# A change to a kernel

A Trainium2 kernel in raw Bass. Each change is traced through the code before it is run; then its result is given, and at the end why.

## The inputs

From the reference program:

~~~python
kernel_name = 'mk_xattn_seq_d1_seqx_r8_8bf6b4'
~~~

The reference program's inputs, by name, type and shape:

~~~text
x: float32 [8, 256, 256]
ctx_2048: float32 [8, 1601, 256]
mask_BxS2_bf1: bool [8, 1601]
L0_xattn_Wq: float32 [256, 256]
L0_xattn_Wk: float32 [256, 256]
L0_xattn_Wv: float32 [256, 256]
L0_xattn_Wo: float32 [256, 256]
L0_xattn_ln_gamma: float32 [256]
L0_xattn_ln_beta: float32 [256]
L0_xattn_gate: float32 [1]
~~~

## The kernel

This version passes the check below. Parts that the changes do not touch are left out, as marked.

~~~python
import struct
from contextlib import ExitStack
import numpy as np
import concourse.bass as bass
from concourse import mybir
ALU = mybir.AluOpType
ACT = mybir.ActivationFunctionType
AX = mybir.AxisListType
F32 = mybir.dt.float32
BF16 = mybir.dt.bfloat16
U8 = mybir.dt.uint8
F32R = mybir.dt.float32r
P = 128
B, T, S, D = 8, 256, 1601, 256
HEADS, HD = 16, 16
SCALE = HD ** -0.5
EPS = 1e-5
MASKED = -1e30
TC = T // P
DC = D // P
SC = -(-S // P)
SPAD = SC * P
SLAST = S - (SC - 1) * P
QUAD = 4
QUADS = HEADS // QUAD
STEPS = QUADS * SC
PARTS = 2
NEGS = 2
BLOCK = 32
TILE = P // 2
PAIRS = HEADS // 2
NEG_ROW = 2 * HD
MASK_ROW = NEG_ROW + NEGS
LOW_ROW = MASK_ROW + 1
ALL_ROWS = LOW_ROW + HD
K_ROWS = ((0, 0), (HD, 0), (LOW_ROW, 1))
Q_ROWS = ((0, 0), (HD, 1), (LOW_ROW, 0))
PIECES = 4
S_EVEN = S + S % 2
CUTS = [min(2 * -(-S_EVEN * p // (2 * PIECES)), S) for p in range(PIECES + 1)]
FIND = 512
BIG = S // FIND
TAIL = S - BIG * FIND
TAIL_EVEN = TAIL + TAIL % 2
BIG_FINDS = QUAD * TC * BIG
FINDS = BIG_FINDS + 2
LINKS = 4
PROBS = 4
WHOLE = 3
DMA = 16
AUDIO_DMAS = -(-SC // 4)
KHALF = 2
LEAD = 18
SEARCHES = sorted(
    ((SC * q - LEAD + n * SC // FINDS) % STEPS, q, n, (SC * q - LEAD + n * SC // FINDS < 0) * 1)
    for q in range(QUADS) for n in range(FINDS)
)
SEARCHES.sort(key=lambda f: (f[0], f[3], f[1], f[2]))
LAST_SEARCH = max(s for s, q, n, d in SEARCHES if q == QUADS - 1 and d == 0)
SIDES = {
    1: "XT0 XT1", 3: "O3- QT0", 5: "XT2 XT3", 7: "A0- XT4", 9: "XT5 QP0", 11: "QP1 ", 13: "XT6 K0",
    15: "K1", 17: "O0 K2", 19: "K3", 21: "F0-", 23: "F1-",
    25: "V0 V1", 27: "V2 V3", 29: "O1 V4", 31: "V5 V6", 33: "V7", 35: "V8", 37: "V9",
    39: "K4", 41: "K5", 43: "O2 K6", 45: "K7", 47: "V10", 49: "V11", 51: "V12",
}
def batch_ahead(name):
    if name.endswith("-"):
        return -1
    return 0 if name in ("O0", "O1", "O2", "", "", "") else 1
UNITS = [(step, name.strip("-").rstrip("0123456789"), int(name.strip("-").lstrip("XTKVQPOAFM")), batch_ahead(name))
         for step, names in sorted(SIDES.items()) for name in names.split()]
FIRST_ORDER = "QT0 QP0 QP1 XT0 XT1 XT2 XT3 XT4 XT5 XT6 K0 V0 V1 K1 V2 V3 K2 K3 V4 V5 V6 V7 V8 K4 K5 K6 K7 V9 V10 V11 V12".split()
FIRST_AT = {f"{u[1]}{u[2]}": at for at, u in enumerate(UNITS) if u[3] == 1}
FIRST_UNITS = [FIRST_AT[name] for name in FIRST_ORDER]
PER = {k: sum(u[1] == k for u in UNITS) for k in {u[1] for u in UNITS}}
FIRST_GROUPS = ((0, 4), (4, 8), (8, SC))
SECOND_DMAS = -(-SC // 2)
STATS_FROM = 20
EPS_STEP = STATS_FROM + SC + 1
REFINE_STEP = EPS_STEP + 2
MIXES = {}
for k in range(STEPS):
    straddles = k % 2 == 1 and k % SC == 0
    MIXES.setdefault((k - k % 2 + (4 if straddles else 2)) % STEPS, []).append(k)
MIXED_COPY = {2 * -(-SC * (q + 1) // 2) % STEPS: q for q in range(QUADS)}
FREE_STEP = LAST_SEARCH + 1
LAST_QUAD = SC * (QUADS - 1)
LAST_MIXES = {}
for k in range(STEPS):
    if k < FREE_STEP or k == LAST_QUAD - 1:
        at = k + (2 if k > 0 and k % SC == 0 else 1)
    elif k < LAST_QUAD:
        at = min(k + 2 + (LAST_QUAD - k) % 2, LAST_QUAD)
    else:
        at = min(k + 2 + (k - LAST_QUAD + 1) % 2, STEPS)
    LAST_MIXES.setdefault(at % STEPS, []).append(k)
LAST_MIXED_COPY = {SC * (q + 1) % STEPS: q for q in range(QUADS)}
def mixes(b, k):
    if k == 0:
        return [(b - 1, step) for step in (LAST_MIXES if b == B else MIXES)[k] if 0 <= b - 1 < B]
    return [(b, step) for step in (LAST_MIXES if b == B - 1 else MIXES).get(k, ()) if 0 <= b < B]
def mixed_copy(b, k):
    if k == 0:
        return (b - 1, QUADS - 1) if 0 <= b - 1 < B else None
    q = (LAST_MIXED_COPY if b == B - 1 else MIXED_COPY).get(k)
    return (b, q) if q is not None and 0 <= b < B else None
SCORE_BANKS, FOUND_BANKS, SIDE_BANKS = 2, 3, 2
HALVES = 2 * STEPS
def score_place(b, at):
    if b < B - 1 or at < 2 * FREE_STEP:
        return at % SCORE_BANKS
    return (at - 2 * FREE_STEP) % (SCORE_BANKS + FOUND_BANKS)
def last_score(b, at):
    for back in range(1, HALVES):
        n = at - back
        if score_place(b if n >= 0 else b - 1, n % HALVES) == score_place(b, at):
            return n
    return None
PE_ORDER = "fAfBf"
PAIR_DMAS = (2 + 2 * len(K_ROWS), 2 * len(K_ROWS))
Q_DMAS = 2 * len(Q_ROWS)
def first_slot(at):
    return FIRST_UNITS.index(at) % (SIDE_BANKS + SCORE_BANKS)
def last_first_unit(slot, at=None):
    before = FIRST_UNITS if at is None else FIRST_UNITS[:FIRST_UNITS.index(at)]
    return [first for first in before if first_slot(first) == slot][-1:]
def last_use(entries, at, banks, b):
    for back in range(0, 2):
        for n in range(at - 1 if back == 0 else len(entries) - 1, -1, -1):
            if n % banks == at % banks and 0 <= b - back + entries[n][3] < B:
                return n, -back
    return None
def xattn_kernel(nc, x, ctx, mask, wq, wk, wv, wo, gamma, beta, gate, out):
    with ExitStack() as stack:
        def sb(name, shape, dt=F32):
            return stack.enter_context(nc.sbuf_tensor(name, shape, dt))
        def ps(name, shape, dt=F32):
            return stack.enter_context(nc.psum_tensor(name, shape, dt))
        def sem(name):
            return stack.enter_context(nc.semaphore(name))
        q_scratch = nc.dram_tensor("q_scratch", (PARTS, KHALF, P, T), F32, kind="Internal").ap()
        neg_scratch = nc.dram_tensor("neg_scratch", (QUADS, BLOCK, P), F32, kind="Internal").ap()
        bias_scratch = nc.dram_tensor("bias_scratch", (B, SPAD), F32, kind="Internal").ap()
        scores = ps("scores", [P, SCORE_BANKS, 2 * T])
        found = ps("found", [P, FOUND_BANKS, 512])
        mixed = ps("mixed", [P, 512])
        sides = ps("sides", [P, SIDE_BANKS, 512])
# ... lines 148 to 217 left out
        rstd_ready = sem("rstd_ready")
        normed = sem("normed")
        audio_high = sem("audio_high")
        v_mask = sem("v_mask")
        audio_in = [sem(f"audio_in{g}") for g in range(AUDIO_DMAS)]
        second_in = [sem(f"second_in{g}") for g in range(SECOND_DMAS)]
# ... lines 224 to 243 left out
        def wait(eng, semaphore, value):
            if value <= 0:
                return
            eng.wait_ge(semaphore, value)
        def wait_pair(eng, pair, times):
            eng.wait_ge(pair_in[pair], DMA * PAIR_DMAS[pair % 2] * times)
        def wait_quad(eng, q, times):
            for pair in (2 * q, 2 * q + 1):
                wait_pair(eng, pair, times)
        def exists(b):
            return 0 <= b < B
        def run_batches(eng, body):
            for b in range(-1, B + 1):
                body(b)
        def side_units(b, k):
            return [(u[1], u[2], b + u[3], at) for at, u in enumerate(UNITS)
                    if u[0] == k and b >= 0 and 0 <= b + u[3] < B]
        def first_unit(name):
            kind = name.rstrip("0123456789")
            return kind, int(name[len(kind):]), 0, FIRST_AT[name]
        def second_audio(g):
            if g < PROBS:
                return probs[:, g, DC * D:DC * D + 2 * D].rearrange("p (c d) -> p c d", d=D)
            return (residual, result, attn)[g - PROBS][:, :, :]
        def raw_audio(n, c):
            return second_audio(c // 2)[:, c % 2, :] if n == 1 else audio[:, c, :]
        def audio_loaded(n, c):
            return (second_in[c // 2], DMA) if n == 1 else (audio_in[c // 4], DMA * (n if n > 1 else 1))
        def groups_of(n):
            if n == 0:
                return [(m, lo, hi) for m, (lo, hi) in enumerate(FIRST_GROUPS)]
            return [(len(FIRST_GROUPS) + n - 1, 0, SC)]
        def is_first(n, at):
            return n == 0 and UNITS[at][3] == 1
        def side_bank(at, n):
            if not is_first(n, at):
                return sides[:, at % SIDE_BANKS, :]
            slot = first_slot(at)
            return sides[:, slot, :] if slot < SIDE_BANKS else scores[:, slot - SIDE_BANKS, :]
        def searches(b, k):
            return [(b + d, q, n, at) for at, (s, q, n, d) in enumerate(SEARCHES)
                    if s == k and 0 <= b + d < B]
        def find_of(n):
            if n >= BIG_FINDS:
                return 1 - n % 2, 0, BIG
            par, piece, c, pair = 1 - n % 2, n // 2 % BIG, n // (2 * BIG) % TC, n // (2 * BIG * TC)
            return 2 * pair + par, c, piece
        def row_tiles(b, k):
            found_first = [find_of(n)[0] % 2 for _, _, n, _ in searches(b, k)][:1] or [1]
            return (1 - found_first[0], found_first[0])
        def score_bank(b, at):
            place = score_place(b, at)
            return scores[:, place, :] if place < SCORE_BANKS else found[:, place - SCORE_BANKS, :]
        def parts_of_k(n, half):
            return k_first if n == 0 and half == 1 else k_parts
        def audio_places(index):
            group, i = divmod(index, DC)
            whole = audio_t[:, index % WHOLE, :]
            if index < PER["XT"] - 1:
                return whole, (slice(0, P), i, slice(4 * P * group, 4 * P * (group + 1)))
            return (whole[:, 0:DC * SLAST].rearrange("p (i s) -> p i s", i=DC),
                    (slice(0, P), slice(0, DC), slice(P * (SC - 1), S)))
        def split_audio(engine, index):
            whole, where = audio_places(index)
            engine.tensor_tensor(audio_lo[where], whole, audio_hi[where].bitcast(F32),
                                 ALU.subtract).then_inc(audio_low, 1)
        def project(out, stationary, moving):
            products = [(i, a, b) for i in range(DC) for a, b in ((0, 0), (0, 1), (1, 0))]
            for at, (i, a, b) in enumerate(products):
                mm = nc.tensor.matmul(out, stationary(a, i), moving(b, i),
                                      start=(at == 0), stop=(at == len(products) - 1))
            return mm
        def weight_bank(n):
            return (found[:, 1, :], found[:, 2, :], scores[:, 0, :], found[:, 0, :])[n]
        def normalise(engine, n, c):
            rows = P if c < SC - 1 else SLAST
            engine.tensor_scalar(audio[0:rows, c, :], raw_audio(n, c)[0:rows], mean_var[0:rows, c, 0:1],
                                 rstd[0:rows, c:c + 1],
                                 ALU.subtract, ALU.mult).then_inc(normed, 1)
        block = stack.enter_context(nc.Block())
        def load_audio(sp, b, groups=range(AUDIO_DMAS)):
            wait(sp, full["XT"], PER["XT"] * b)
            for g in groups:
                if g < AUDIO_DMAS - 1:
                    sp.dma_start(audio[:, 4 * g:4 * g + 4, :],
                                 ctx[b, 4 * P * g:4 * P * (g + 1), :].rearrange("(c p) d -> p c d", p=P))\
                      .then_inc(audio_in[g], DMA)
                else:
                    sp.dma_start(audio[0:SLAST, SC - 1, :], ctx[b, (SC - 1) * P:S, :])\
                      .then_inc(audio_in[g], DMA)
        def load_second(sp):
            for g in range(SECOND_DMAS):
                if g < SECOND_DMAS - 1:
                    sp.dma_start(second_audio(g), ctx[1, 2 * P * g:2 * P * (g + 1), :].rearrange("(c p) d -> p c d", p=P))\
                      .then_inc(second_in[g], DMA)
                else:
                    sp.dma_start(second_audio(g)[0:SLAST, 0, :], ctx[1, (SC - 1) * P:S, :]).then_inc(second_in[g], DMA)
        def load_text(sp, b):
            wait(sp, full["QT"], b)
            sp.dma_start(text[:, :, :], x[b].rearrange("(c p) d -> p c d", p=P)).then_inc(text_in, DMA)
        @block.sync
        def _(sp):
            def load_weight(n):
                sp.dma_start(w_in[:, n], (wk, wv, wq, wo)[n].rearrange("(c p) d -> p c d", p=P))\
                  .then_inc(w_loaded[n], DMA)
            sp.dma_start(mask_u8[:, :], mask).then_inc(mask_in, DMA)
            load_audio(sp, 0, [0])
            load_weight(2)
            load_text(sp, 0)
            load_audio(sp, 0, range(1, AUDIO_DMAS))
            for n in (0, 1):
                load_weight(n)
            load_weight(3)
            load_second(sp)
            sp.wait_ge(bias_ready, 1)
            sp.dma_start(bias_scratch, bias).then_inc(bias_stored, DMA)
            def load_q(n):
# ... lines 361 to 367 left out
                if n == 0:
                    sp.wait_ge(pool_ready, 1)
                for par in range(2):
                    for row, part in Q_ROWS:
                        first = TILE * par + row
                        sp.dma_start(q_rows[first:first + HD, n % 2].bitcast(F32),
                                     q_scratch[part].rearrange("h (s j d) t -> j d (h s) t", j=2, d=HD)[par])\
                          .then_inc(q_in, DMA)
            def load_k(n, q):
                wait(sp, k_low, PER["K"] * n + PIECES * (q // 2 + 1))
                wait(sp, scores_full, HALVES * (n - 1) + 2 * SC * (q + 1))
                if n == 0:
                    sp.wait_ge(ones_ready, q + 1)
                for par in range(2):
                    row = TILE * par + MASK_ROW
                    sp.dma_start(k_rows[row:row + 1, 2 * q:2 * q + 2, :].bitcast(F32),
                                 bias_scratch[n:n + 1, :].unsqueeze(1).broadcast_to([1, 2, SPAD]))\
                      .then_inc(pair_in[2 * q], DMA)
                for j in range(QUAD):
                    frm = P // 2 * (q % 2) + HD * j
                    for row, part in K_ROWS:
                        first = TILE * (j % 2) + row
                        sp.dma_start(k_rows[first:first + HD, 2 * q + j // 2, 0:S].bitcast(F32),
                                     parts_of_k(n, q // 2)[frm:frm + HD, part, 0:S].bitcast(F32))\
                          .then_inc(pair_in[2 * q + j // 2], DMA)
            def load_neg(n, q):
                sp.wait_ge(max_turned, QUADS * n + q + 1)
                wait(sp, neg_in[q], 2 * DMA * n)
                sp.dma_start(neg_scratch[q].rearrange("r (i t) -> i r t", i=P // BLOCK), neg_turned[:, :])                  .then_inc(neg_stored[q], DMA)
                sp.wait_ge(neg_stored[q], DMA * (n + 1))
                rows = neg_scratch[q].rearrange("(p a s) t -> a p (s t)", a=2, s=2 * TC)
                for par in range(2):
                    row = TILE * par + NEG_ROW
                    sp.dma_start(q_rows[row:row + NEGS, n % 2, 2 * q:2 * q + 2, :].bitcast(F32)
                                   .rearrange("p h t -> p (h t)"), rows[par, 0:NEGS]).then_inc(neg_in[q], DMA)
            sp.wait_ge(bias_stored, DMA)
            def body(b):
# ... lines 405 to 426 left out
                if b == 0:
                    sp.wait_ge(normed, 2 * SC)
                if exists(b):
                    wait(sp, taken["F"], PER["F"] * b)
# ... lines 431 to 442 left out
        def _(pe):
            pe.wait_ge(ident_ready, 1)
            def transpose_weight(n):
                pe.wait_ge(w_loaded[n], DMA)
                for i in range(DC):
                    for o in range(DC):
                        mm = nc.tensor.transpose(weight_bank(n)[:, D * i + P * o:D * i + P * (o + 1)],
                                                 w_in[:, n, o, P * i:P * (i + 1)], ident[:, :])
                mm.then_inc(full["W"], 1)
            def transpose_mask():
                pe.wait_ge(mask_f_ready, 1)
                for c in range(SC):
                    mm = nc.tensor.transpose(found[:, 0, B * c:B * (c + 1)], mask_f[:, P * c:P * (c + 1)],
                                             ident[0:B, 0:B])
                mm.then_inc(full["MT"], 1)
            def free_first(at):
                _, kind, index, _ = UNITS[at]
                pe.wait_ge(k_low if kind == "K" else taken[kind], index + 1)
            def free_side(b, at):
# ... lines 462 to 467 left out
                if b == 0 and (last is None or last[1] < 0):
                    for first in last_first_unit(at % SIDE_BANKS):
                        free_first(first)
                elif last is not None:
                    _, kind, index, d = UNITS[last[0]]
                    pe.wait_ge(taken[kind], PER[kind] * (b + last[1] + d - (kind == "K")) + index + 1)
            def unit(kind, index, n, at):
# ... lines 475 to 494 left out
                elif kind == "XT":
                    if index < PER["XT"] - 1:
                        group, i = divmod(index, DC)
                        pe.wait_ge(normed, SC * n + 4 * group + 4)
                        for c in range(4):
                            mm = nc.tensor.transpose(side[:, P * c:P * (c + 1)],
                                                     audio[:, 4 * group + c, P * i:P * (i + 1)], ident[:, :])
                    else:
                        pe.wait_ge(normed, SC * (n + 1))
                        for i in range(DC):
                            mm = nc.tensor.transpose(side[:, P * i:P * i + SLAST],
# ... lines 506 to 538 left out
            def score(b, k, half):
# ... lines 540 to 546 left out
                if b == 0 and at < SCORE_BANKS:
                    for first in last_first_unit(SIDE_BANKS + at):
                        free_first(first)
                if c == 0 and half == 0:
                    pe.wait_ge(neg_in[q], 2 * DMA * (b + 1))
                first = TILE * row_tiles(b, k)[half]
                for j in range(2):
                    mm = nc.tensor.matmul(score_bank(b, at)[:, T * j:T * (j + 1)],
                                          k_rows[first:first + ALL_ROWS, 2 * q + j, P * c:P * (c + 1)],
                                          q_rows[first:first + ALL_ROWS, b % 2, 2 * q + j, :],
                                          start=True, stop=True)
                mm.then_inc(scores_full, 1)
            def find(b, body_b, q, n, at):
# ... lines 560 to 571 left out
                j, c, piece = find_of(n)
                first = TILE * (j % 2)
                rows = slice(first, first + ALL_ROWS)
                bank = found[:, at % FOUND_BANKS, :]
                if piece < BIG:
                    pair = 2 * q + j // 2
# ... lines 578 to 585 left out
                                              start=True, stop=True)
                mm.then_inc(found_full, 1)
            def mix(b, k):
                q, c = divmod(k, SC)
                pe.wait_ge(probs_ready, HALVES * b + 2 * k + 2)
                if c == 0:
                    wait(pe, mixed_taken, QUADS * b + q)
                if q == 0:
                    pe.wait_ge(taken["V"], SC * b + c + 1)
                if q == 0 and c == 0:
                    pe.wait_ge(v_mask, b + 1)
                tiles = row_tiles(b, k)
                for j in range(QUAD):
                    at = 2 * tiles.index(j % 2) + j // 2
                    mm = nc.tensor.matmul(mixed[32 * j:32 * j + HD + 1, 0:T], v_rows[:, b % 2, c, QUAD * q + j, :],
                                          probs[:, k % PROBS, T * at:T * (at + 1)],
                                          start=(c == 0), stop=(c == SC - 1))
                mm.then_inc(mixed_done, 1)
            def body(b):
                for k in range(STEPS):
                    finds = iter(searches(b, k))
                    for what in PE_ORDER + "f" * FINDS:
                        if what in "AB" and exists(b):
                            score(b, k, "AB".index(what))
                        if what == "f":
                            search = next(finds, None)
                            if search is not None:
                                batch, q, n, at = search
                                find(batch, b, q, n, at)
                    for of, step in mixes(b, k):
                        mix(of, step)
                    for kind, index, n, at in side_units(b, k):
                        free_side(b, at)
                        unit(kind, index, n, at)
            def setup():
                transpose_mask()
                transpose_weight(2)
                for name in FIRST_ORDER:
                    if name == "XT2":
                        transpose_weight(0)
                        transpose_weight(1)
                    if name == "V4":
                        pe.wait_ge(taken["MT"], 1)
                        transpose_weight(3)
                    kind, index, n, at = first_unit(name)
                    free_side(-1, at)
                    unit(kind, index, n, at)
                pe.wait_ge(dve_ready, 1)
            setup()
            run_batches(pe, body)
        @block.scalar
        def _(act):
            act.dma_start(gamma_c[:, :], gamma.rearrange("(c p) -> p c", p=P),
                          allow_slow_non_contiguous=True).then_inc(consts_in, DMA)
            act.dma_start(beta_c[:, :], beta.rearrange("(c p) -> p c", p=P),
                          allow_slow_non_contiguous=True).then_inc(consts_in, DMA)
            act.dma_start(gate_c[:, :], gate.partition_broadcast(P)).then_inc(consts_in, DMA)
            act.wait_ge(mask_in, DMA)
            act.wait_ge(mask_pad, 1)
            nc.scalar.activation(mask_f[:, 0:S], mask_u8[:, :], ACT.Copy).then_inc(mask_f_ready, 1)
            act.wait_ge(mask_f_ready, 1)
            nc.scalar.activation(bias, mask_f[:, :], ACT.Copy, bias=MASKED, scale=-MASKED)\
                .then_inc(bias_ready, 1)
            act.wait_ge(consts_in, 3 * DMA)
            nc.scalar.activation(tanh_gate[:, :], gate_c[:, :], ACT.Tanh).then_inc(gate_ready, 1)
            def take_weight(n, count):
                act.wait_ge(full["W"], count)
                to = w_hi[:, n] if n < 2 else w_t[:, n - 2]
                nc.scalar.activation(to.rearrange("p i o -> p (i o)"), weight_bank(n), ACT.Copy)\
                    .then_inc(taken["W"], 1)
            def take_mask():
                act.wait_ge(full["MT"], 1)
                nc.scalar.activation(mask_t[:, :, :].rearrange("p c b -> p (c b)"), found[:, 0, 0:SC * B],
                                     ACT.Copy).then_inc(taken["MT"], 1)
            def take(kind, index, n, at):
                side = side_bank(at, n)
                if kind == "XT":
                    act.wait_ge(full["XT"], PER["XT"] * n + index + 1)
                    wait(act, audio_low, PER["XT"] * n + max(index + 1 - WHOLE, 0))
                    last_unit = index == PER["XT"] - 1
                    if not last_unit:
                        group, i = divmod(index, DC)
                        spans = [(i, 4 * P * group, 4 * P, 0)]
                    else:
                        spans = [(i, P * (SC - 1), SLAST, P * i) for i in range(DC)]
                    for i, to, width, frm in spans:
                        whole = audio_t[:, index % WHOLE, SLAST * i * last_unit:SLAST * i * last_unit + width]
                        for tile in (whole, audio_hi[:, i, to:to + width])[:2 if n == 0 else 1]:
                            last = nc.scalar.activation(tile, side[:, frm:frm + width], ACT.Identity,
                                                        bias=beta_c[:, i:i + 1], scale=gamma_c[:, i:i + 1])
                    last.then_inc(taken["XT"], 1)
                elif kind == "QT":
                    act.wait_ge(full["QT"], n + 1)
                    nc.scalar.activation(text_t[:, :, :].rearrange("p i t -> p (i t)"), side[:, 0:DC * T],
                                         ACT.Copy).then_inc(taken["QT"], 1)
                elif kind == "QP":
                    act.wait_ge(full["QP"], PER["QP"] * n + index + 1)
                    wait(act, q_stored, DMA * n)
                    nc.scalar.activation(q_parts[:, 0, T * index:T * (index + 1)], side[:, 0:T], ACT.Copy, scale=SCALE)\
                        .then_inc(q_high, 1)
                elif kind == "K":
                    half, piece = divmod(index, PIECES)
                    act.wait_ge(full["K"], PER["K"] * n + index + 1)
                    lo, hi = CUTS[piece], CUTS[piece + 1]
                    if n == 0:
                        if index == PIECES:
                            act.wait_ge(bias_stored, DMA)
                        nc.scalar.activation(parts_of_k(n, half)[:, 0, lo:hi], side[:, 0:hi - lo], ACT.Copy)\
                            .then_inc(k_high, 1)
                    else:
                        act.wait_ge(k_low, PER["K"] * n + index - 1)
                        nc.scalar.activation(k_whole[:, piece % 2, 0:hi - lo], side[:, 0:hi - lo], ACT.Copy)\
                            .then_inc(taken["K"], 1)
                elif kind == "V":
                    act.wait_ge(full["V"], PER["V"] * n + index + 1)
                    if index == 0 and n == 0:
                        act.wait_ge(taken["MT"], 1)
                    if index == 0 and n == 1:
                        for q in (2, 3):
                            wait_quad(act, q, 1)
                    if index == 0:
                        wait(act, mixed_done, STEPS * (n - 1))
                    rows = P if index < SC - 1 else SLAST
                    nc.scalar.activation(v_rows[0:rows, n % 2, index, :, 0:HD],
                                         side[0:rows, 0:D].rearrange("p (h d) -> p h d", d=HD),
                                         ACT.Copy, scale=mask_t[0:rows, index, n:n + 1]).then_inc(taken["V"], 1)
                elif kind == "A":
                    act.wait_ge(full["A"], n + 1)
                    nc.scalar.activation(attn_t[:, :, :].rearrange("p m t -> p (m t)"), side[:, :], ACT.Copy)\
                        .then_inc(taken["A"], 1)
            def body(b):
                for k in range(STEPS):
                    if b == 0 and k == 0:
                        act.wait_ge(normed, SC + 2 * PROBS)
                    if exists(b):
                        wait(act, mixed_done, STEPS * b + k - PROBS + 1)
                        for half in range(2):
                            at = 2 * k + half
                            act.wait_ge(scores_full, HALVES * b + at + 1)
                            nc.scalar.activation(probs[:, k % PROBS, 2 * T * half:2 * T * (half + 1)],
                                                 score_bank(b, at), ACT.Exp)\
                                .then_inc(probs_ready, 1)
                    for unit in side_units(b, k):
                        take(*unit)
            def setup():
                take_mask()
                take_weight(2, 1)
                act.wait_ge(dve_ready, 1)
                for name in FIRST_ORDER:
                    if name == "XT2":
                        take_weight(0, 2)
                        take_weight(1, 3)
                    if name == "V4":
                        take_weight(3, 4)
                    take(*first_unit(name))
            setup()
            run_batches(act, body)
        @block.vector
        def _(dve):
            nc.vector.memset(mask_f[:, S:SPAD], 0.0).then_inc(mask_pad, 1)
            nc.vector.memset(audio_hi[:, :, S:S_EVEN].bitcast(F32), 0.0).then_inc(even_pad, 1)
            nc.vector.memset(audio_lo[:, :, S:S_EVEN].bitcast(F32), 0.0).then_inc(even_pad, 1)
            nc.vector.memset(mean_var[:, :, :], 1.0)
            nc.vector.memset(minus_half[:, :], -0.5)
            nc.vector.memset(neg_parts[:, :].bitcast(F32), 0.0)
            for buf in range(2):
                nc.vector.memset(v_rows[64:P, buf, SC - 1], 0.0)
            nc.vector.memset(mixed[:, :], 0.0).then_inc(dve_ready, 1)
            dve.wait_ge(dve_ready, 1)
            dve.wait_ge(ident_ready, 1)
            def search(b, q, n, at):
                quad = QUADS * b + q
                j, c, piece = find_of(n)
                dve.wait_ge(found_full, FINDS * quad + n + 1)
                bank = found[:, at % FOUND_BANKS, :]
                if piece < BIG:
                    row = TC * (2 * (j % 2) + j // 2) + c
                    last = nc.vector.tensor_reduce(piece_max[:, q % 2, row, piece:piece + 1], bank[:, 0:FIND],
                                                   AX.X, ALU.max)
                else:
                    first = 2 * TC * (j % 2)
                    last = nc.vector.tensor_reduce(
                        piece_max[:, q % 2, first:first + 2 * TC, piece],
                        bank[:, 0:2 * TC * TAIL_EVEN].rearrange("p (i s) -> p i s", s=TAIL_EVEN)[:, :, 0:TAIL],
                        AX.X, ALU.max)
                last.then_inc(found_taken, 1)
            def split_max(b, q, link):
                quad = QUADS * b + q
                if link == 0:
                    dve.wait_ge(found_taken, FINDS * (quad + 1))
                    nc.vector.tensor_reduce(neg_max[:, :], piece_max[:, q % 2], AX.X, ALU.max, negate=True)\
                        .then_inc(max_chain, 1)
                    return
                dve.wait_ge(max_chain, (LINKS - 1) * quad + link)
# ... lines 780 to 789 left out
            def chained(nb, nq):
                return nb == B - 1 or nb == 0 and nq == 0
            def split_weights():
                for n in range(2):
                    dve.wait_ge(taken["W"], n + 2)
                    nc.vector.tensor_tensor(w_lo[:, n].rearrange("p i o -> p (i o)"), weight_bank(n),
                                            w_hi[:, n].rearrange("p i o -> p (i o)").bitcast(F32),
                                            ALU.subtract).then_inc(w_low, 1)
            def take(kind, index, n, at):
                side = side_bank(at, n)
                if kind == "K" and n == 0:
                    dve.wait_ge(k_high, index + 1)
                    half, piece = divmod(index, PIECES)
                    lo, hi = CUTS[piece], CUTS[piece + 1]
                    parts = parts_of_k(n, half)
                    nc.vector.tensor_tensor(parts[:, 1, lo:hi], side[:, 0:hi - lo],
                                            parts[:, 0, lo:hi].bitcast(F32), ALU.subtract)\
                        .then_inc(k_low, 1)
                elif kind == "QP":
                    dve.wait_ge(q_high, PER["QP"] * n + index + 1)
                    part = slice(T * index, T * (index + 1))
                    nc.vector.scalar_tensor_tensor(q_parts[:, 1, part], side[:, 0:T], SCALE, q_parts[:, 0, part].bitcast(F32),
                                                   ALU.mult, ALU.subtract).then_inc(taken["QP"], 1)
                elif kind == "O":
                    quad = QUADS * n + index
                    if quad == 0:
                        dve.wait_ge(normed, 2 * SC)
                    dve.wait_ge(full["O"], quad + 1)
                    sums = side[:, 0:TC * P].rearrange("p (c j e) -> p c j e", c=TC, j=QUAD)
                    nc.vector.reciprocal(inv_sum[:, :, :], sums[:, :, :, HD]).then_inc(inverted, 1)
                    dve.wait_ge(inverted, quad + 1)
                    width = QUAD * HD
                    nc.vector.tensor_tensor(
                        attn[:, :, width * index:width * (index + 1)].rearrange("p c (j d) -> p c j d", j=QUAD),
                        sums[:, :, :, 0:HD],
                        inv_sum[:, :, :].unsqueeze(3).broadcast_to([P, TC, QUAD, HD]),
                        ALU.mult).then_inc(taken["O"], 1)
                elif kind == "XT" and n == 0:
                    dve.wait_ge(taken["XT"], index + 1)
                    split_audio(nc.vector, index)
                elif kind == "F":
                    dve.wait_ge(full["F"], PER["F"] * n + index + 1)
                    dve.wait_ge(residual_in, DMA * (n + 1))
                    if n == 0:
                        dve.wait_ge(gate_ready, 1)
                    wait(dve, stored, DMA * n)
                    nc.vector.scalar_tensor_tensor(
                        result[:, index, :], side[:, 0:D], tanh_gate[:, 0:1], residual[:, index, :], ALU.mult, ALU.add)\
                        .then_inc(taken["F"], 1)
            def statistics(n, c):
                if c % 4 == 0 or n == 1:
                    dve.wait_ge(*audio_loaded(n, c))
                rows = P if c < SC - 1 else SLAST
                nc.vector.bn_stats(bn[0:rows, c, :], raw_audio(n, c)[0:rows]).then_inc(stats, 1)
            def aggregate(n, c):
                rows = P if c < SC - 1 else SLAST
                dve.wait_ge(stats, SC * n + c + 1)
                nc.vector.bn_aggr(mean_var[0:rows, c, :], bn[0:rows, c, :]).then_inc(moments, 1)
            def add_eps(group, lo, hi, done):
                dve.wait_ge(moments, done)
                nc.vector.tensor_scalar(var_eps[:, lo:hi], mean_var[:, lo:hi, 1], EPS, None, ALU.add)\
                    .then_inc(eps_added, 1)
            def refine(link, group, lo, hi):
                y, t = rstd0[:, lo:hi], [newton[:, i, lo:hi] for i in range(2)]
                if link == 0:
                    dve.wait_ge(powered, group + 1)
                    nc.vector.tensor_tensor(t[0], y, y, ALU.mult).then_inc(newton_chain, 1)
                    return
                dve.wait_ge(newton_chain, 2 * group + link)
                if link == 1:
                    nc.vector.scalar_tensor_tensor(t[1], var_eps[:, lo:hi], -0.5, t[0], ALU.mult, ALU.mult)\
                        .then_inc(newton_chain, 1)
                else:
                    nc.vector.scalar_tensor_tensor(rstd[:, lo:hi], t[1], 1.5, y, ALU.add, ALU.mult)\
                        .then_inc(rstd_ready, 1)
            def gather(n, lo, hi):
                for c in range(lo, hi):
                    statistics(n, c)
                    if c > lo:
                        aggregate(n, c - 1)
                aggregate(n, hi - 1)
            def centre(group, lo, hi):
                for link in range(3):
                    refine(link, group, lo, hi)
                dve.wait_ge(rstd_ready, group + 1)
                for c in range(lo, hi):
                    normalise(nc.vector, 0, c)
            def normalisation(n, k):
                if not exists(n) or n == 1:
                    return []
                pieces = []
                if k == STATS_FROM:
                    wait(dve, normed, SC * n)
                if STATS_FROM <= k < STATS_FROM + SC:
                    pieces.append(lambda: statistics(n, k - STATS_FROM))
                if STATS_FROM < k <= STATS_FROM + SC:
                    pieces.append(lambda: aggregate(n, k - STATS_FROM - 1))
                if k == EPS_STEP:
                    pieces.append(lambda: add_eps(*groups_of(n)[0], SC * (n + 1)))
                if k == REFINE_STEP:
                    pieces += [lambda i=i: refine(i, *groups_of(n)[0]) for i in range(2)]
                if k == REFINE_STEP + 1:
                    pieces.append(lambda: refine(2, *groups_of(n)[0]))
                return pieces
            def setup():
                first, second, third = groups_of(0)
                gather(0, *first[1:])
                add_eps(*first, first[2])
                centre(*first)
                gather(0, *second[1:])
                add_eps(*second, second[2])
                take(*first_unit("QP0"))
                gather(0, *third[1:])
                add_eps(*third, third[2])
                take(*first_unit("QP1"))
                centre(*second)
                centre(*third)
                take(*first_unit("XT0"))
                take(*first_unit("XT1"))
                split_weights()
                take(*first_unit("XT2"))
                take(*first_unit("XT3"))
                take(*first_unit("K0"))
                for name in ("XT4", "XT5", "XT6", "K1", "K2", "K3"):
                    take(*first_unit(name))
                dve.wait_ge(normed, SC)
                gather(1, 0, SC)
                add_eps(*groups_of(1)[0], 2 * SC)
                for name in ("K4", "K5", "K6", "K7"):
                    take(*first_unit(name))
                for link in range(3):
                    refine(link, *groups_of(1)[0])
            setup()
            def body(b):
                for k in range(STEPS):
                    pieces = normalisation(b + 2, k)
                    for nb, nq, n, at in searches(b, k):
                        search(nb, nq, n, at)
                        if n == FINDS - 1:
                            split_max(nb, nq, 0)
                            if chained(nb, nq):
                                for link in range(1, LINKS):
                                    split_max(nb, nq, link)
                        elif n < LINKS - 1 and QUADS * nb + nq > 0:
                            of, quad = nb - (nq == 0), (nq - 1) % QUADS
                            if not chained(of, quad):
                                split_max(of, quad, n + 1)
                        if pieces:
                            pieces.pop(0)()
                    for unit in side_units(b, k):
                        take(*unit)
                    if mixed_copy(b, k):
                        of, q = mixed_copy(b, k)
                        quad = QUADS * of + q
                        dve.wait_ge(mixed_done, STEPS * of + SC * (q + 1))
                        wait(dve, full["O"], quad)
                        nc.vector.tensor_copy(mixed_sb[:, :], mixed[:, 0:T]).then_inc(mixed_taken, 1)
                    for piece in pieces:
                        piece()
            run_batches(dve, body)
        @block.gpsimd
        def _(pool):
            nc.gpsimd.memset(ident[:, :], 0.0).then_inc(ident0, 1)
            pool.wait_ge(ident0, 1)
            nc.gpsimd.affine_select(out=ident[:, :], in_=ident[:, :], compare_op=ALU.not_equal, fill=1.0,
                                    base=0, pattern=[[-1, P]], channel_multiplier=1).then_inc(ident_ready, 1)
            pool.wait_ge(ident_ready, 1)
            nc.gpsimd.memset(q_rows[:, :, :, :].rearrange("p a h t -> p (a h t)").bitcast(F32), 1.0)\
                .then_inc(pool_ready, 1)
            pool.wait_ge(pool_ready, 1)
            def clear_negs(n, pars=range(2)):
                for par in pars:
                    rows = slice(TILE * par + NEG_ROW, TILE * par + NEG_ROW + NEGS)
                    nc.gpsimd.memset(q_rows[rows, n % 2].rearrange("p h t -> p (h t)").bitcast(F32), 0.0)\
                        .then_inc(q_cleared, 1)
                    pool.wait_ge(q_cleared, 2 * n + par + 1)
            def ones_of_k(q):
                nc.gpsimd.memset(k_rows[:, 2 * q:2 * q + 2, :].rearrange("p h s -> p (h s)").bitcast(F32), 1.0)\
                    .then_inc(ones_ready, 1)
                pool.wait_ge(ones_ready, q + 1)
            def power(group, lo, hi):
                pool.wait_ge(eps_added, group + 1)
                nc.gpsimd.tensor_tensor(rstd0[:, lo:hi], var_eps[:, lo:hi], minus_half[:, lo:hi], ALU.pow)\
                    .then_inc(powered, 1)
                pool.wait_ge(powered, group + 1)
            def mask_columns(n):
                if n == 1:
                    for q in (2, 3):
                        wait_quad(pool, q, 1)
                wait(pool, mixed_done, STEPS * (n - 1))
                nc.gpsimd.tensor_copy(v_rows[:, n % 2, :, :, HD],
                                      mask_t[:, :, n:n + 1].broadcast_to([P, SC, HEADS])).then_inc(v_mask, 1)
            def split_k(n, index):
                half, piece = divmod(index, PIECES)
                lo, hi = CUTS[piece], CUTS[piece + 1]
                pool.wait_ge(taken["K"], PER["K"] * (n - 1) + index + 1)
                if piece == 0:
                    for q in (range(2) if n == 1 and half == 0 else (2 * (1 - half), 2 * (1 - half) + 1)):
                        wait_quad(pool, q, n + half)
                whole = k_whole[:, piece % 2, 0:hi - lo]
                nc.gpsimd.tensor_copy(k_parts[:, 0, lo:hi], whole).then_inc(k_high, 1)
                pool.wait_ge(k_high, PER["K"] * n + index + 1)
                nc.gpsimd.tensor_tensor(k_parts[:, 1, lo:hi], whole, k_parts[:, 0, lo:hi].bitcast(F32),
                                        ALU.subtract).then_inc(k_low, 1)
                pool.wait_ge(k_low, PER["K"] * n + index + 1)
            def body(b):
                n = b + 1
                if exists(n) and n > 0:
                    wait(pool, scores_full, HALVES * (n - 1))
                    pool.wait_ge(normed, SC * (n + 1))
                    if n == 1:
                        pool.wait_ge(max_turned, 1)
                    clear_negs(n)
                    for u in range(PER["XT"]):
                        pool.wait_ge(taken["XT"], PER["XT"] * n + u + 1)
                        whole, where = audio_places(u)
                        nc.gpsimd.tensor_copy(audio_hi[where], whole).then_inc(audio_high, 1)
                        pool.wait_ge(audio_high, PER["XT"] * (n - 1) + u + 1)
                        split_audio(nc.gpsimd, u)
                    pool.wait_ge(audio_low, PER["XT"] * (n + 1))
                    for index in range(PIECES):
                        split_k(n, index)
                if n == 0:
                    pool.wait_ge(taken["MT"], 1)
                if exists(n):
                    mask_columns(n)
                if n == 0:
                    for q in range(1, QUADS):
                        ones_of_k(q)
                if exists(b + 2):
                    group, lo, hi = groups_of(b + 2)[0]
                    power(group, lo, hi)
                    pool.wait_ge(rstd_ready, group + 1)
                    if n == 0:
                        pool.wait_ge(taken["XT"], PER["XT"])
                    for c in range(SC):
                        normalise(nc.gpsimd, b + 2, c)
                        if c % 3 == 2 and n > 0:
                            pool.wait_ge(normed, SC * (b + 2) + c + 1)
                            split_k(n, PIECES + c // 3)
                elif exists(n):
                    for index in range(PIECES, PER["K"]):
                        split_k(n, index)
            first, second, third = groups_of(0)
            clear_negs(0, [0])
            power(*first)
            clear_negs(0, [1])
            power(*second)
            power(*third)
            ones_of_k(0)
            run_batches(pool, body)
_INS = ["x", "ctx_2048", "mask_BxS2_bf1", "L0_xattn_Wq", "L0_xattn_Wk", "L0_xattn_Wv", "L0_xattn_Wo",
        "L0_xattn_ln_gamma", "L0_xattn_ln_beta", "L0_xattn_gate"]
def kernel(**inputs):
    import concourse.bacc as bacc
    from concourse.bass_utils import run_bass_kernel_spmd
    nc = bacc.Bacc("TRN2", target_bir_lowering=False, num_devices=1)
    arrays, args = {}, []
    for name in _INS:
        a = np.ascontiguousarray(inputs[name])
        arrays[f"in_{name}"] = a
        args.append(nc.dram_tensor(f"in_{name}", a.shape, mybir.dt.from_np(a.dtype), kind="ExternalInput").ap())
    out = nc.dram_tensor("out_dram", (B, T, D), F32, kind="ExternalOutput").ap()
    xattn_kernel(nc, *args, out)
    r = run_bass_kernel_spmd(nc, [arrays], core_ids=[0])
    return r.results[0]["out_dram"]
~~~

## The check

Each version is built for the chip and then run in the instruction-level simulator with its race detector on. The run must end, and the outputs must be finite and agree with the reference within bounds. A version can fail by a data race, a semaphore race, a deadlock, NaN or inf, wrong values, a read of memory that it has not written, or a refusal by the build. The simulator fills memory that was never written with NaN and refuses most reads of bytes that still belong to an earlier tile. The race detector takes semaphore waits and drains, with what follows from them, as order. Queue order serves between TensorE's matmuls and transposes, except in the row-tile case below; on another engine it does not order a compute instruction's write after an earlier compute instruction's read, whatever the distance. It also counts as data races, when nothing orders them, two engines on one PSUM bank and 32-partition quadrant, reads included; two matmuls from different row tiles of one tiling mode into one bank and quadrant; and two Pool instructions in which different Q7 cores both read or both write the same 16 partitions, the cores being counted from each operand's start partition. A wait on an engine's compute instruction covers its earlier compute instructions. Most reads of SBUF or PSUM bytes last written under another tensor's name are refused, padding included.

## Change 1, to the kernel above

~~~diff
--- before.py
+++ after.py
@@ -69,7 +69,7 @@
     return 0 if name in ("O0", "O1", "O2", "", "", "") else 1
 UNITS = [(step, name.strip("-").rstrip("0123456789"), int(name.strip("-").lstrip("XTKVQPOAFM")), batch_ahead(name))
          for step, names in sorted(SIDES.items()) for name in names.split()]
-FIRST_ORDER = "QT0 QP0 QP1 XT0 XT1 XT2 XT3 XT4 XT5 XT6 K0 V0 V1 K1 V2 V3 K2 K3 V4 V5 V6 V7 V8 K4 K5 K6 K7 V9 V10 V11 V12".split()
+FIRST_ORDER = "QT0 XT0 XT1 QP0 QP1 XT2 XT3 K0 V0 V1 XT4 XT5 XT6 V2 V3 K1 V4 V5 K2 K3 V6 V7 V8 V9 V10 V11 V12 K4 K5 K6 K7".split()
 FIRST_AT = {f"{u[1]}{u[2]}": at for at, u in enumerate(UNITS) if u[3] == 1}
 FIRST_UNITS = [FIRST_AT[name] for name in FIRST_ORDER]
 PER = {k: sum(u[1] == k for u in UNITS) for k in {u[1] for u in UNITS}}
@@ -314,7 +314,7 @@
                                       start=(at == 0), stop=(at == len(products) - 1))
             return mm
         def weight_bank(n):
-            return (found[:, 1, :], found[:, 2, :], scores[:, 0, :], found[:, 0, :])[n]
+            return (found[:, 1, :], found[:, 2, :], scores[:, 1, :], found[:, 0, :])[n]
         def normalise(engine, n, c):
             rows = P if c < SC - 1 else SLAST
             engine.tensor_scalar(audio[0:rows, c, :], raw_audio(n, c)[0:rows], mean_var[0:rows, c, 0:1],
@@ -624,7 +624,7 @@
                     if name == "XT2":
                         transpose_weight(0)
                         transpose_weight(1)
-                    if name == "V4":
+                    if name == "K4":
                         pe.wait_ge(taken["MT"], 1)
                         transpose_weight(3)
                     kind, index, n, at = first_unit(name)
@@ -735,7 +735,7 @@
                     if name == "XT2":
                         take_weight(0, 2)
                         take_weight(1, 3)
-                    if name == "V4":
+                    if name == "K4":
                         take_weight(3, 4)
                     take(*first_unit(name))
             setup()
@@ -898,19 +898,16 @@
                 centre(*first)
                 gather(0, *second[1:])
                 add_eps(*second, second[2])
-                take(*first_unit("QP0"))
                 gather(0, *third[1:])
                 add_eps(*third, third[2])
-                take(*first_unit("QP1"))
                 centre(*second)
+                for name in ("XT0", "XT1"):
+                    take(*first_unit(name))
+                split_weights()
                 centre(*third)
-                take(*first_unit("XT0"))
-                take(*first_unit("XT1"))
-                split_weights()
-                take(*first_unit("XT2"))
-                take(*first_unit("XT3"))
-                take(*first_unit("K0"))
-                for name in ("XT4", "XT5", "XT6", "K1", "K2", "K3"):
+                for name in ("QP0", "QP1"):
+                    take(*first_unit(name))
+                for name in ("XT2", "XT3", "K0", "XT4", "XT5", "XT6", "K1", "K2", "K3"):
                     take(*first_unit(name))
                 dve.wait_ge(normed, SC)
                 gather(1, 0, SC)
@@ -957,8 +954,8 @@
             nc.gpsimd.memset(q_rows[:, :, :, :].rearrange("p a h t -> p (a h t)").bitcast(F32), 1.0)\
                 .then_inc(pool_ready, 1)
             pool.wait_ge(pool_ready, 1)
-            def clear_negs(n, pars=range(2)):
-                for par in pars:
+            def clear_negs(n):
+                for par in range(2):
                     rows = slice(TILE * par + NEG_ROW, TILE * par + NEG_ROW + NEGS)
                     nc.gpsimd.memset(q_rows[rows, n % 2].rearrange("p h t -> p (h t)").bitcast(F32), 0.0)\
                         .then_inc(q_cleared, 1)
@@ -1014,6 +1011,9 @@
                 if exists(n):
                     mask_columns(n)
                 if n == 0:
+                    pool.wait_ge(v_mask, 1)
+                    pool.wait_ge(normed, SC)
+                    clear_negs(0)
                     for q in range(1, QUADS):
                         ones_of_k(q)
                 if exists(b + 2):
@@ -1030,13 +1030,9 @@
                 elif exists(n):
                     for index in range(PIECES, PER["K"]):
                         split_k(n, index)
-            first, second, third = groups_of(0)
-            clear_negs(0, [0])
-            power(*first)
-            clear_negs(0, [1])
-            power(*second)
-            power(*third)
             ones_of_k(0)
+            for group in groups_of(0):
+                power(*group)
             run_batches(pool, body)
 _INS = ["x", "ctx_2048", "mask_BxS2_bf1", "L0_xattn_Wq", "L0_xattn_Wk", "L0_xattn_Wv", "L0_xattn_Wo",
         "L0_xattn_ln_gamma", "L0_xattn_ln_beta", "L0_xattn_gate"]
~~~

### Trace

1. The hunks, in order:
- `FIRST_ORDER` is permuted, so `first_slot` and `last_first_unit` (over `sides` banks 0/1 and `scores` banks 0/1) change.
- `weight_bank(2)` moves from `scores[:, 0, :]` to `scores[:, 1, :]`.
- PE: `transpose_weight(3)` into `found[:, 0, :]` moves from V4 to K4.
- ACT: `take_weight(3, 4)` moves likewise.
- DVE setup: QP0/QP1 come after `centre(*third)`; XT0, XT1 and `split_weights()` come before it.
- Pool: `clear_negs` loses `pars`.
- Pool body at n = 0: waits `v_mask` 1 and `normed` SC, then `clear_negs(0)`.
- Pool setup: `ones_of_k(0)` first, then the three powers.

2. New slots modulo four: QT0 0, XT0 1, XT1 2, QP0 3; QP1 0, XT2 1, XT3 2, K0 3; V0 0, V1 1, XT4 2, XT5 3; XT6 0, V2 1, V3 2, K1 3; V4 0, V5 1, K2 2, K3 3; V6 0, V7 1, V8 2, V9 3; V10 0, V11 1, V12 2, K4 3; K5 0, K6 1, K7 2. The list still holds all 31 names: one QT, two QP, seven XT, eight K and thirteen V. Counts by kind stay ascending, as `index + 1` requires.

3. Does the Wq transpose collide with an early unit? It occupies `scores` bank 1. XT1 uses `scores` bank 0, so it does not touch it. QP0 takes slot 3, which is `scores` bank 1. QP0 needs `w_t[:, 0]`, written by the same ACT instruction that reads the bank and raises `taken["W"]` to 1. The wait is in the omitted part of `unit`, but the operand itself depends on it. In the old order XT0 would have used bank 1 without needing that weight; the bank move matches the new order.

4. Does the setup cycle? PE runs QT0, XT0, XT1, QP0, QP1, then W0, W1. XT0 and XT1 need `normed` 4, given by `centre(*first)`. QP1 reuses slot 0 after ACT takes QT0. ACT takes QP0 and QP1, then the weights to counts 2 and 3. DVE, meanwhile, has passed `centre(*second)`, so `normed` is 8; it takes XT0 and XT1 (`taken["XT"]` 1 and 2), then waits for W counts 2 and 3. Neither ACT nor PE needs a DVE QP subtraction before those weights. DVE then raises `normed` to 13 and takes QP0, QP1. PE K0 reuses slot 3 and waits for `taken["QP"]` 1; DVE reaches it before its own K0. No cycle here.

5. Middle trips: ACT XT3 waits `audio_low` 1, XT4 waits 2, XT5 waits 3, XT6 waits 4. DVE order is XT0, XT1, XT2, XT3, K0, XT4, so each is available. PE XT5 reuses K0's slot and needs `k_low` 1; DVE K0 precedes its XT4. K0 covers columns 0 to 402, inside group 0 (512 columns). K1 ends at 802, inside group 1; K2 and K3 come after XT6. V0 and V1 need group 0 only; V4 and later come after XT6. The exact waits in `unit` are omitted; K0 cannot already demand all seven splits, since the old DVE took K0 before XT4.

6. The tail: V9 reuses K3 (`k_low` 4), which DVE gives before `gather(1, 0, SC)`. K4 waits V9, K5 V10, K6 V11, K7 V12. DVE's gather needs only second-batch DMAs and `normed` 13, so K4 to K7 get drained. At b = 0, scores bank 0 was last K7 and bank 1 last K4; `last_first_unit` recomputes both and `free_first` waits on `k_low`. The sides banks end in K5 and K6 and follow the same path.

7. Does W3's later position expose `found[:, 0, :]`? Before it, PE waits `taken["MT"]` 1, closing the mask reader. After it, ACT copies W3 just before K4. Finds of batch 0 begin at step 34 of b = -1. Indices with smaller steps number 26 + 26 + 16 = 68, so the first three finds use banks 68 % 3 = 2, 0, 1. The second find overwrites W3's bank.

8. Which printed order protects that overwrite? The slot waits for K4 to K7 name V10 to V13 as counts, all earlier on ACT than `take_weight(3, 4)`. Formerly later V waits covered it. The quad-0 key load needs `k_low` 4 only, also earlier. An explicit `taken["W"]` 4 wait in `find` would close this; its waits are left out. This is the riskiest point, unresolved by printed lines and not a demonstrated race. The PSUM bank rule in the Trainium skill makes an unordered ACT read and PE write here an error.

9. `clear_negs(0)` writes rows 32-33 and 96-97 of buffer 0. The q DMAs write rows 0-31, 35-50, 64-95 and 99-114, so they do not overlap. The wholesale memset is closed by `pool_ready`. The self-wait values are 1 and 2, then 3 and 4 for n = 1.

10. Does a find see rows of ones, now that `ones_of_k(0)` no longer follows the clear? The old path through `ones_ready`, `load_k` and `pair_in` is gone. For batch 1 nothing in that path covers the clear either, so a consumer must use `q_cleared` directly, in the omitted lines of `find` or `load_q`; a per-batch threshold covers batch 0. `load_neg` follows `max_turned`, hence the batch-0 finds.

11. Are the new pool waits reachable? `v_mask` 1 comes from `mask_columns(0)` just before, which needs only the mask. `normed` 13 needs all three powers, now issued before `run_batches`. Its further increments come from gather group 3, whose `rstd_ready` follows DVE's wait for 13, or from Pool itself later. So the wait has one meaning. `ones_of_k(0)` ahead of `power` needs no other engine, and later `ones_of_k` calls wait for their own counts 2 to 4. Q7 overlap is held by the waits after each memset; the `v_mask` wait closes the column copy before the clear.

12. The slot schedule, weight bank and Pool order fit together, with the W2 bank closed by QP0's operand dependency. The riskiest new access is the find into `found` bank 0 against ACT's W3 copy; its closing line, if present, is unseen in `find`. The second risk is the batch-0 clear, and batch 1's need points to a direct wait. No printed line shows a failure. The forecast is a pass, with a data race as the main alternative.

Verdict before the run: it passes the check (chance of passing: 72 in 100).

### Result

The version passed the check.

## Why change 1 passed

A near version failed with a data race:

~~~text
PsumBankConflict: PSUM bank conflict (core 0): PE WRITE(scores) and the earlier Activation READ(scores) both use PSUM bank 0, partitions 0-31, and nothing orders them: the earlier instruction is Activation instruction #8 and engine PE is only synchronized with Activation instructions through #4.
Prior Instruction I-9629 : ACT Activation wait:S[full_W]>=1 out=[dt.float32@w_t_set:[[1024, 128], [1, 512]]] in=[dt.float32@scores_set:[[1024, 128], [1, 512]], 0, 1, 0] func=ActivationFunctionType.Copy  update:S[taken_W]++1
[cut]
~~~

From that version to this one:

~~~diff
--- before.py
+++ after.py
@@ -315,5 +315,5 @@
             return mm
         def weight_bank(n):
-            return (found[:, 1, :], found[:, 2, :], scores[:, 0, :], found[:, 0, :])[n]
+            return (found[:, 1, :], found[:, 2, :], scores[:, 1, :], found[:, 0, :])[n]
         def normalise(engine, n, c):
             rows = P if c < SC - 1 else SLAST
@@ -1012,4 +1012,5 @@
                     mask_columns(n)
                 if n == 0:
+                    pool.wait_ge(v_mask, 1)
                     pool.wait_ge(normed, SC)
                     clear_negs(0)
~~~

The easiest place to break is the Wq transpose bank. `transpose_weight(2)` writes `weight_bank(2)`, and ACT copies it out in `take_weight(2, 1)`. In the new `FIRST_ORDER` the slots begin QT0 0, XT0 1, XT1 2, QP0 3, so XT1 lands in `scores` bank 0 and QP0 in bank 1. XT1's printed wait is `pe.wait_ge(normed, SC * n + 4 * group + 4)`, which says nothing about ACT's copy.

With `scores[:, 0, :]`, the near version reports PE WRITE(scores) against ACT's copy into `w_t_set`, both in PSUM bank 0. ACT's eighth instruction is that copy, after three DMAs and the mask, bias, tanh and mask-transpose activations. PE knew ACT only through #4, the `mask_f` copy. The PE write is likely XT1; the cut message does not name it.

`scores[:, 1, :]` makes QP0 the next writer. QP0 multiplies by `w_t`, which that same ACT copy produces, so the wait for the operand also orders the bank reuse. That wait stands in left-out lines of `unit`. In the kernel before the change, bank 0 first went to QP1, likewise a reader of `w_t`. The deciding rule, one engine at a time per bank and quadrant unless ordered, is in the message and in the Trainium skill's PSUM page.

On a chip. No chip run of this version is shown, and a pass in the simulator leaves that open.

The trace in hindsight. The forecast was right. Step 3 decided it: XT1 in bank 0, QP0 in bank 1 behind its own operand.

Step 10 is false: "For batch 1 nothing in that path covers the clear either". `load_k(1, 0)` waits for `k_low` 8 + 4 = 12, and Pool's `split_k` raises it from 8 to 12 after `clear_negs(1)`; the inference to `q_cleared` falls.

Step 11 is false: "Its further increments come from gather group 3". `normed` rises only in `normalise`; beyond 13 every increment is Pool's.

Steps 8 and 10 rested on left-out lines. The pass settles for the checker that W3's copy and the batch-0 clear are ordered before the finds; the lines remain unseen. Steps 3, 5 and 7 recount correctly.

To carry over. When a start-up order that hands out PSUM banks is permuted, recompute the next writer of every bank borrowed for a temporary, and check that this writer waits for the temporary's reader, through its own operand or an explicit wait.
